# A change to a kernel

A Trainium2 kernel in Tile for eight cores. Each change is traced through the code before it is run; then its result is given, and at the end why.

## The inputs

From the reference program:

~~~python
kernel_name = 'mk_conv_seq_d2_conv_nchw512_r4_034d18'
~~~

The reference program's inputs, by name, type and shape, before any split over the cores:

~~~text
x: bfloat16 [32, 128, 32, 32]
L0_conv_W_theta: bfloat16 [64, 128]
L0_conv_b_theta: bfloat16 [64]
L0_conv_W_phi: bfloat16 [64, 128]
L0_conv_b_phi: bfloat16 [64]
L0_conv_W_fuse: bfloat16 [128, 128]
L0_conv_b_fuse: bfloat16 [128]
L1_conv_gn_w: bfloat16 [128]
L1_conv_gn_b: bfloat16 [128]
L1_conv_q_w: bfloat16 [128, 128]
L1_conv_q_b: bfloat16 [128]
L1_conv_k_w: bfloat16 [128, 128]
L1_conv_k_b: bfloat16 [128]
L1_conv_v_w: bfloat16 [128, 128]
L1_conv_v_b: bfloat16 [128]
L1_conv_p_w: bfloat16 [128, 128]
L1_conv_p_b: bfloat16 [128]
~~~

## The kernel

This version passes the check below.

~~~python
import numpy as np
import concourse.bass as bass
import concourse.tile as tile
from concourse import mybir
from concourse.libnrt import get_dma_mask_from_physical
from concourse.replica_groups import logical_to_physical_core_id
BF = mybir.dt.bfloat16
F32 = mybir.dt.float32
ALU = mybir.AluOpType
ACTF = mybir.ActivationFunctionType
ET = mybir.EngineType
N_CORES = 8
NIMG = 4
C = 128
HW = 1024
NK = HW // 128
EPS = 1e-5
GROUPS = [(0, 3), (3, 3), (6, 2)]
NHALF = 3
LAST_GROUPS = [(0, 2), (2, 2), (4, 1), (5, 1), (6, 1), (7, 1)]
CHUNKS = {3: 2, 2: 4, 1: 8}
def steps_of(groups):
    return [(g, k, CHUNKS[n]) for g, (_, n) in enumerate(groups) for k in range(0, NK, CHUNKS[n])]
SUM_LO, SUM_HI = 2.0 ** -80, 2.0 ** 80
def input_shard_spec():
    return {"x": (("core_a", "core_b", "hbm"), None, None, None)}
def kernel(tc: tile.TileContext, ins: dict, outs: list) -> None:
    nc = tc.nc
    x = ins["x"]
    out = outs[0]
    xv = x.rearrange("n c h w -> n c (h w)")
    ov = out.rearrange("n c h w -> c n (h w)")
    with (
        tc.tile_pool(name="const", bufs=1) as cp,
        tc.tile_pool(name="xp", bufs=1) as xp,
        tc.tile_pool(name="work", bufs=2) as wp,
        tc.tile_pool(name="pp", bufs=4) as pp,
        tc.tile_pool(name="small", bufs=4) as sp,
        tc.psum_pool(name="ps_s", bufs=2) as ps_s,
        tc.psum_pool(name="ps_o", bufs=2) as ps_o,
        tc.psum_pool(name="ps_m", bufs=2) as ps_m,
    ):
        xs = [xp.tile([C, HW], BF, name=f"x{i}") for i in range(NIMG)]
        def ld(eng, name, shape, src):
            t = cp.tile(shape, BF, name=name)
            eng.dma_start(out=t[:], in_=src)
            return t
        col = lambda ap: ap.rearrange("(p o) -> p o", o=1)
        w_th = ld(nc.sync, "w_th", [64, C], ins["L0_conv_W_theta"][:, :])
        w_ph = ld(nc.sync, "w_ph", [64, C], ins["L0_conv_W_phi"][:, :])
        nc.sync.dma_start(out=xs[0][:, 0:512], in_=xv[0][:, 0:512])
        w_fu = ld(nc.sync, "w_fu", [C, C], ins["L0_conv_W_fuse"][:, :])
        nc.sync.dma_start(out=xs[0][:, 512:HW], in_=xv[0][:, 512:HW])
        warm = cp.tile([C, 512], BF, name="warm")
        nc.vector.memset(warm[:], 0.0)
        ident = cp.tile([C, C], BF, name="ident")
        nc.vector.memset(ident[:], 1.0)
        nc.gpsimd.affine_select(out=ident[:], in_=ident[:], compare_op=ALU.is_equal, fill=0.0,
                                base=0, pattern=[[-1, C]], channel_multiplier=1)
        b_th = ld(nc.gpsimd, "b_th", [64, 1], col(ins["L0_conv_b_theta"]))
        b_fu = ld(nc.gpsimd, "b_fu", [C, 1], col(ins["L0_conv_b_fuse"]))
        nc.sync.dma_start(out=xs[1][:], in_=xv[1])
        w_q = ld(nc.sync, "w_q", [C, C], ins["L1_conv_q_w"][:, :])
        w_k = ld(nc.sync, "w_k", [C, C], ins["L1_conv_k_w"][:, :])
        w_v = ld(nc.sync, "w_v", [C, C], ins["L1_conv_v_w"][:, :])
        w_p = ld(nc.sync, "w_p", [C, C], ins["L1_conv_p_w"][:, :])
        gn_w = ld(nc.gpsimd, "gn_w", [C, 1], col(ins["L1_conv_gn_w"]))
        gn_b = ld(nc.gpsimd, "gn_b", [C, 1], col(ins["L1_conv_gn_b"]))
        q_b = ld(nc.gpsimd, "q_b", [C, 1], col(ins["L1_conv_q_b"]))
        v_b = ld(nc.gpsimd, "v_b", [C, 1], col(ins["L1_conv_v_b"]))
        p_b = ld(nc.gpsimd, "p_b", [C, 1], col(ins["L1_conv_p_b"]))
        for i in range(2, NIMG):
            nc.sync.dma_start(out=xs[i][:], in_=xv[i])
        gmat = cp.tile([C, C // 4, 4], F32, name="gmat")
        nc.vector.memset(gmat[:], 0.25)
        nc.gpsimd.affine_select(out=gmat[:], in_=gmat[:], compare_op=ALU.is_ge, fill=0.0,
                                base=0, pattern=[[-4, C // 4], [0, 4]], channel_multiplier=1)
        nc.gpsimd.affine_select(out=gmat[:], in_=gmat[:], compare_op=ALU.is_ge, fill=0.0,
                                base=3, pattern=[[4, C // 4], [0, 4]], channel_multiplier=-1)
        vts = []
        for i in range(3):
            vt = cp.tile([C, NK, C + 1], BF, name=f"vt{i}")
            nc.vector.memset(vt[:, :, C:C + 1], 1.0)
            vts.append(vt)
        ones = cp.tile([C, 1], BF, name="ones")
        nc.vector.memset(ones[:], 1.0)
        mhalf = cp.tile([C, 1], F32, name="mhalf")
        nc.vector.memset(mhalf[:], -0.5)
        gnw_f = cp.tile([C, 1], F32, name="gnw_f")
        gnb_f = cp.tile([C, 1], F32, name="gnb_f")
        bfu_f = cp.tile([C, 1], F32, name="bfu_f")
        def mm(o, l, r, start=True, stop=True, **k):
            return nc.tensor.matmul(o, l, r, start=start, stop=stop, **k)
        def misc(shape, dt=F32):
            return ps_m.tile(shape, dt, name="misc")
        wps = ps_o.tile([C, 512], F32, name="o")
        def busy(n):
            for _ in range(n):
                mm(wps[:, 0:256], warm[:, 0:C], warm[:, 0:256])
        def combined(wl, wr, nm):
            ps = misc([C, C])
            mm(ps[:], wl[:], wr[:])
            t = cp.tile([C, C], BF, name=nm)
            nc.vector.tensor_copy(out=t[:], in_=ps[:])
            return t
        def combined_bias(w, b, nm, add=None):
            ps = misc([C, 1])
            mm(ps[:], w[:], b[:])
            t = cp.tile([C, 1], F32, name=nm)
            if add is None:
                nc.vector.tensor_copy(out=t[:], in_=ps[:])
            else:
                nc.vector.tensor_tensor(out=t[:], in0=ps[:], in1=add[:], op=ALU.add)
            return t
        def transposed(w, nm):
            ps = misc([C, C], BF)
            nc.tensor.transpose(ps[:], w[:], ident[:])
            t = cp.tile([C, C], BF, name=nm)
            nc.vector.tensor_copy(out=t[:], in_=ps[:])
            return t
        L0 = {}
        L1 = {}
        def l1_weights():
            for d, b in ((bfu_f, b_fu), (gnw_f, gn_w), (gnb_f, gn_b)):
                nc.gpsimd.tensor_copy(out=d[:], in_=b[:])
            L1.update(at=combined(w_q, w_k, "at1"), scale=float(C) ** -0.5)
            yield
            L1.update(ab=combined_bias(w_k, q_b, "ab1"))
            wpT = transposed(w_p, "wpT")
            yield
            L1.update(wv=combined(w_v, wpT, "wv1"), bo=combined_bias(wpT, v_b, "bo1", add=p_b))
            yield
        vcnt = [0]
        recips = cp.tile([C, 2 * NIMG, NK], F32, name="recips")
        class Unit:
            def __init__(self, L, layer, i):
                self.L, self.layer, self.i = L, layer, i
                self.groups = LAST_GROUPS if layer == 1 and i == NIMG - 1 else GROUPS
                self.steps = steps_of(self.groups)
                self.vt = vts[vcnt[0] % 3]
                self.n = vcnt[0]
                vcnt[0] += 1
                self.S, self.P, self.O = {}, {}, {}
            def begin(self, src, resid, res):
                self.src, self.resid, self.res = src, resid, res
                self.y = wp.tile([C, HW], BF, name="y", bufs=2)
                self.on = wp.tile([C, NK, C], BF, name="on", bufs=2)
            def prep_y(self, g):
                q0, n = GROUPS[g]
                sl = slice(q0 * 128, (q0 + n) * 128)
                ps = misc([C, n * 128])
                mm(ps[:], self.L["at"][:], self.src[:, sl])
                nc.vector.tensor_scalar(out=self.y[:, sl], in0=ps[:],
                                        scalar1=self.L["ab"][:, 0:1], scalar2=None, op0=ALU.add)
            def prep_v(self, h):
                ps = misc([C, 4, C])
                for j in range(4):
                    k = 4 * h + j
                    mm(ps[:, j, :], self.src[:, k * 128:(k + 1) * 128], self.L["wv"][:])
                nc.vector.tensor_copy(out=self.vt[:, 4 * h:4 * h + 4, 0:C], in_=ps[:])
            def first_y(self):
                w, e = 256, GROUPS[0][1] * 128
                s0, s1 = (ps_s.tile([C, 2, 512], F32, name="s") for _ in range(2))
                mm(s0[:, 0, 0:w], self.L["at"][:], self.src[:, 0:w])
                mm(s1[:, 0, 0:e - w], self.L["at"][:], self.src[:, w:e])
                nc.scalar.activation(self.y[:, 0:w], s0[:, 0, 0:w], ACTF.Identity, bias=self.L["ab"][:, 0:1])
                nc.vector.tensor_scalar(out=self.y[:, w:e], in0=s1[:, 0, 0:e - w],
                                        scalar1=self.L["ab"][:, 0:1], scalar2=None, op0=ALU.add)
            def first_v(self, h):
                ps = misc([C, 2, C])
                for j in range(2):
                    k = 2 * h + j
                    mm(ps[:, j, :], self.src[:, k * 128:(k + 1) * 128], self.L["wv"][:])
                nc.vector.tensor_copy(out=self.vt[:, 2 * h:2 * h + 2, 0:C], in_=ps[:])
            def first_scores(self):
                w = GROUPS[0][1] * 128
                p = pp.tile([C, 2, w], BF, name="p")
                for k in range(2):
                    s = ps_s.tile([C, 2, 512], F32, name="s")[:, 0, 0:w] if k else ps_o.tile([C, w], F32, name="o")[:]
                    mm(s, self.src[:, k * 128:(k + 1) * 128], self.y[:, 0:w])
                    nc.scalar.activation(p[:, k], s, ACTF.Exp, scale=self.L["scale"])
                    self.first_v(k)
                self.P[0] = p
            def scores(self, st):
                g, k0, kn = self.steps[st]
                q0, n = self.groups[g]
                w = n * 128
                s = ps_s.tile([C, 2, 512], F32, name="s")
                for j in range(kn):
                    k = k0 + j
                    o = s[:, j // (kn // 2), (j % (kn // 2)) * w:(j % (kn // 2) + 1) * w]
                    mm(o, self.src[:, k * 128:(k + 1) * 128], self.y[:, q0 * 128:q0 * 128 + w])
                p = pp.tile([C, kn, w], BF, name="p")
                sv = s[:, :, 0:w] if kn == 2 else s[:].rearrange("p a (b w) -> p (a b) w", w=w)
                nc.scalar.activation(p[:], sv, ACTF.Exp, scale=self.L["scale"])
                self.P[st] = p
            def av(self, st, within=None):
                g, k0, kn = self.steps[st]
                q0, n = self.groups[g]
                if k0 == 0:
                    self.O[g] = ps_o.tile([C, n, C + 1], F32, name="o")
                p, o = self.P.pop(st), self.O[g]
                for j in range(kn):
                    k = k0 + j
                    for q in range(n):
                        mm(o[:, q, :], p[:, j, q * 128:(q + 1) * 128], self.vt[:, k, :],
                           start=(k == 0 and q == 0), stop=(k == NK - 1), skip_group_check=True)
                    if within and j == kn * 3 // 4 - 1:
                        within()
                if k0 + kn == NK:
                    self.norm(g)
            def last(self, st, late):
                g, k0, kn = self.steps[st]
                p = self.P.pop(st)
                s = ps_s.tile([C, 2, 512], F32, name="s")
                self.O[g] = o = s[:, 0:1, 0:C + 1]
                for k in range(kn):
                    mm(o[:, 0, :], p[:, k, :], self.vt[:, k, :], start=(k == 0), stop=(k == kn - 1))
                    if k == 1:
                        late()
                self.norm(g)
            def norm(self, g):
                q0, n = self.groups[g]
                o = self.O.pop(g)
                r = recips[:, self.n, q0:q0 + n]
                nc.vector.reciprocal(out=r, in_=o[:, :, C])
                if self.groups is LAST_GROUPS and g >= len(self.groups) - 2:
                    nc.scalar.activation(self.on[:, q0, :], o[:, 0, 0:C], ACTF.Identity, scale=r)
                    return
                nc.vector.tensor_tensor(
                    out=self.on[:, q0:q0 + n, :], in0=o[:, :, 0:C],
                    in1=r.unsqueeze(2).to_broadcast([C, n, C]), op=ALU.mult)
            def post(self, g):
                q0, n = self.groups[g]
                sl = slice(q0 * 128, (q0 + n) * 128)
                t = misc([C, n * 128], BF)
                for q in range(n):
                    nc.tensor.transpose(t[:, q * 128:(q + 1) * 128], self.on[:, q0 + q, :], ident[:])
                nc.vector.scalar_tensor_tensor(
                    out=self.res(g), in0=t[:], scalar=self.L["bo"][:, 0:1], in1=self.resid[:, sl],
                    op0=ALU.add, op1=ALU.add)
                if self.layer == 0:
                    if g == 0:
                        self.st = sp.tile([C, len(self.groups), 6], F32, name="st")
                    nc.vector.bn_stats(out=self.st[:, g, :], in_=self.res(g))
        def group_norm(x1, st):
            mv = sp.tile([C, 2], F32, name="mv")
            nc.vector.bn_aggr(out=mv[:], in_=st[:])
            nc.vector.scalar_tensor_tensor(out=mv[:, 1:2], in0=mv[:, 0:1], scalar=mv[:, 0:1],
                                           in1=mv[:, 1:2], op0=ALU.mult, op1=ALU.add)
            yield
            ps = misc([C, 2])
            mm(ps[:], gmat[:].rearrange("p a b -> p (a b)"), mv[:])
            yield
            g = sp.tile([C, 2], F32, name="g")
            nc.vector.tensor_copy(out=g[:], in_=ps[:])
            nv = sp.tile([C, 1], F32, name="nv")
            nc.vector.scalar_tensor_tensor(out=nv[:], in0=g[:, 0:1], scalar=g[:, 0:1],
                                           in1=g[:, 1:2], op0=ALU.mult, op1=ALU.subtract)
            rs = sp.tile([C, 1], F32, name="rs")
            nc.vector.tensor_scalar(out=nv[:], in0=nv[:], scalar1=0.0, scalar2=-1.0,
                                    op0=ALU.min, op1=ALU.mult)
            nc.vector.tensor_scalar(out=nv[:], in0=nv[:], scalar1=EPS, scalar2=None, op0=ALU.add)
            nc.gpsimd.tensor_tensor(out=rs[:], in0=nv[:], in1=mhalf[:], op=ALU.pow)
            yield
            a = sp.tile([C, 1], F32, name="a")
            nc.vector.tensor_tensor(out=a[:], in0=rs[:], in1=gnw_f[:], op=ALU.mult)
            nb = sp.tile([C, 1], F32, name="nb")
            nc.vector.scalar_tensor_tensor(out=nb[:], in0=g[:, 0:1], scalar=a[:, 0:1],
                                           in1=gnb_f[:], op0=ALU.mult, op1=ALU.subtract)
            h = wp.tile([C, HW], BF, name="h")
            nc.vector.tensor_scalar(out=h[:], in0=x1[:], scalar1=a[:, 0:1], scalar2=nb[:, 0:1],
                                    op0=ALU.mult, op1=ALU.subtract)
            yield h
        x1s = [xp.tile([C, HW], BF, name=f"x1_{i}") for i in range(NIMG)]
        WHOLE = NIMG - 2
        PIECES = [(i, 0, HW) for i in range(WHOLE)]
        PIECES += [(NIMG - 2, q0 * 128, n * 128) for q0, n in GROUPS]
        PIECES += [(NIMG - 1, q0 * 128, 256) for q0 in range(0, NK, 2)]
        HALVED = range(len(PIECES) - NHALF, len(PIECES))
        gather = [xp.tile([C, N_CORES, w], BF, name=f"ga{j}") for j, (_, _, w) in enumerate(PIECES)]
        flag = cp.tile([1, 1], F32, name="flag")
        flags = cp.tile([1, N_CORES, 1], F32, name="flags")
        def check_sums():
            f = sp.tile([C, 2 * NIMG * NK], F32, name="f")
            ok = sp.tile([C, 2 * NIMG * NK], BF, name="ok")
            rv = recips[:].rearrange("p u q -> p (u q)")
            nc.vector.tensor_scalar(out=f[:], in0=rv, scalar1=1.0 / SUM_HI, scalar2=None, op0=ALU.is_ge)
            nc.vector.scalar_tensor_tensor(out=ok[:], in0=rv, scalar=1.0 / SUM_LO, in1=f[:],
                                           op0=ALU.is_le, op1=ALU.mult)
            return ok
        def count(ok):
            ps = misc([1, 2 * NIMG * NK])
            mm(ps[:], ones[:], ok[:])
            nc.vector.tensor_reduce(out=flag[:], in_=ps[:], op=ALU.min, axis=mybir.AxisListType.X)
        with tc.manual_schedule(engines={ET.PE, ET.DVE, ET.Activation, ET.Pool}), \
             tc.collective(replica_groups=[list(range(N_CORES))],
                           shared_outs=[g[:] for g in gather] + [flags[:]], sems=len(PIECES) + NHALF + 2) as cc:
            FAR = {p: len(PIECES) + j for j, p in enumerate(HALVED)}
            LOCAL, FLAG = len(PIECES) + NHALF, len(PIECES) + NHALF + 1
            LATE = len(PIECES) - 2
            def part(t):
                return lambda g: t[:, GROUPS[g][0] * 128:(GROUPS[g][0] + GROUPS[g][1]) * 128]
            def own(u):
                def at(g):
                    q0, n = u.groups[g]
                    for piece, (pi, c0, w) in enumerate(PIECES):
                        if pi == u.i and c0 <= q0 * 128 < c0 + w:
                            return gather[piece][:, 0, q0 * 128 - c0:(q0 + n) * 128 - c0]
                return at
            def send(piece):
                now = piece < LATE
                for arm in tc.SwitchCoreId([ET.Pool, ET.SP] if now else [ET.Pool]):
                    rank, base, dst, masks = routes(arm)
                    if rank == 0:
                        cc.wait_entry_barrier(synchronizes=[gather[piece][:, 1:8, :]])
                        if now:
                            store(piece, masks)
                    else:
                        far = rank >= 4 and piece in FAR
                        cc.remote_dma(gather[piece][:, rank, :], gather[piece][:, 0, :],
                                      remote_sem=cc.sems[FAR[piece] if far else piece],
                                      pid=dst % 8, routing_id=arm.pa.rid,
                                      dma_engine_mask=masks[rank], local_sem=cc.sems[LOCAL])
            def routes(arm):
                rank = arm.logical % 8
                base = arm.logical - rank
                node = arm.pa.node_id
                dst = logical_to_physical_core_id(base, node)
                masks = {r: get_dma_mask_from_physical(logical_to_physical_core_id(base + r, node), dst)
                         for r in range(1, 8)}
                return rank, base, dst, masks
            def store(piece, masks):
                i, c0, w = PIECES[piece]
                halves = [(piece, 0, 4), (FAR[piece], 4, 8)] if piece in FAR else [(piece, 0, 8)]
                for sem, r0, r1 in halves:
                    first = max(r0, 1)
                    total = sum(masks[r].bit_count() for r in range(first, r1))
                    cc.wait_inc(cc.sems[sem], total, acquire=[gather[piece][:, first:r1, :]])
                    nc.sync.dma_start(out=ov.rearrange("c (r i) f -> c r i f", r=8)[:, r0:r1, i, c0:c0 + w],
                                      in_=gather[piece][:, r0:r1, :])
            def finish():
                for arm in tc.SwitchCoreId([ET.Pool, ET.SP]):
                    rank, base, dst, masks = routes(arm)
                    if rank == 0:
                        for piece in range(LATE, len(PIECES)):
                            store(piece, masks)
                    else:
                        cc.wait_inc(cc.sems[LOCAL], len(PIECES) * masks[rank].bit_count(),
                                    acquire_for_writing=[g[:, 0, :] for g in gather], block_collective=True)
            def deliver(u, g):
                q0, n = u.groups[g]
                for piece, (pi, c0, w) in enumerate(PIECES):
                    if pi == u.i and c0 <= q0 * 128 < c0 + w:
                        if (q0 + n) * 128 == c0 + w:
                            send(piece)
            order = [(0, 0), (0, 1), (1, 0), (0, 2), (1, 1), (0, 3), (1, 2), (1, 3)]
            l0 = {}
            def begin(u, h=None):
                if u.layer == 0:
                    u.begin(xs[u.i], xs[u.i], part(x1s[u.i]))
                    l0[u.i] = u
                else:
                    u.begin(h, x1s[u.i], own(u))
            gns = {}
            def norm(u, k):
                if k == 0:
                    gns[u.i] = group_norm(x1s[u.i], l0[u.i].st)
                h = next(gns[u.i])
                if k == 3:
                    begin(u, h)
            def plan(n):
                at, after = ({st: [] for st in range(len(units[n].steps))} for _ in range(2))
                u = units[n]
                if n == 0:
                    w = l1_weights()
                    for st in (2, 3, 4):
                        at[st].append(lambda: next(w))
                else:
                    at[0].append(lambda: u.prep_v(1))
                    at[2 if n in (1, 6, 7) else 3].append(lambda: u.prep_y(2))
                if n + 1 < len(units):
                    nx = units[n + 1]
                    if nx.layer == 0:
                        at[5].append(lambda: begin(nx))
                    elif nx.i in gns:
                        for st, k in ((0, 1), (1, 2), (2, 3)):
                            at[st].append(lambda k=k: norm(nx, k))
                    else:
                        after[1].append(lambda: norm(nx, 0))
                        for st, k in ((3, 1), (3, 2), (4, 3)):
                            at[st].append(lambda k=k: norm(nx, k))
                    at[6].append(lambda: nx.prep_y(0))
                    at[7].append(lambda: nx.prep_v(0))
                    at[8].append(lambda: nx.prep_y(1))
                if n + 2 < len(units) and units[n + 2].layer == 1 and units[n].i != units[n + 2].i:
                    at[9].append(lambda: norm(units[n + 2], 0))
                return at, after
            units = [Unit(L0 if layer == 0 else L1, layer, i) for layer, i in order]
            u0 = units[0]
            busy(11)
            wact = sp.tile([C, 1], F32, name="wact")
            nc.scalar.activation(wact[:], warm[:, 0:1], ACTF.Exp)
            L0.update(at=combined(w_th, w_ph, "at0"), bo=bfu_f, scale=0.125)
            busy(1)
            L0.update(ab=combined_bias(w_ph, b_th, "ab0"))
            u0.begin(xs[0], xs[0], part(x1s[0]))
            l0[0] = u0
            u0.first_y()
            L0["wv"] = transposed(w_fu, "wv0")
            busy(2)
            u0.first_scores()
            u0.scores(1)
            u0.prep_y(1)
            u0.av(0)
            u0.scores(2)
            u0.prep_v(1)
            u0.av(1)
            u0.scores(3)
            u0.prep_y(2)
            pend = []
            for n, u in enumerate(units):
                nxt = units[n + 1] if n + 1 < len(units) else None
                at, after = plan(n)
                NS = len(u.steps)
                for st in range(2 if n == 0 else 0, NS):
                    if st + 2 < NS:
                        u.scores(st + 2)
                    elif nxt is not None:
                        nxt.scores(st + 2 - NS)
                    for f in at[st]:
                        f()
                    def post():
                        if pend and pend[0][2] <= (n, st):
                            pu, pg, _ = pend.pop(0)
                            pu.post(pg)
                            if pu.layer == 1:
                                deliver(pu, pg)
                    if nxt is None and st == NS - 1:
                        u.last(st, post)
                        for g in (len(u.groups) - 2, len(u.groups) - 1):
                            u.post(g)
                        deliver(u, g)
                        break
                    if nxt is not None or st < 2:
                        post()
                    for f in after[st]:
                        f()
                    g, k0, kn = u.steps[st]
                    ending = nxt is None and st >= 2 and pend
                    block = ending and u.groups[pend[0][1]][1] == 1
                    u.av(st, within=post if ending and not block else None)
                    if block and st + 3 <= NS:
                        post()
                    if k0 + kn == NK:
                        lag = 1 if nxt is None and st + 3 < NS else 2
                        pend.append((u, g, (n, st + lag) if st + lag < NS else (n + 1, st + lag - NS)))
            count(check_sums())
            inc = cc.remote_dma_broadcast_einops(flags[:], flag[:], remote_sem=cc.sems[FLAG],
                                                 repeat="R p c -> S p R c")
            finish()
            cc.wait_inc(cc.sems[FLAG], inc, acquire=[flags[:]])
        low = sp.tile([1, 1], F32, name="low")
        bad = sp.tile([1, 1], mybir.dt.int32, name="bad")
        nc.vector.tensor_reduce(out=low[:], in_=flags[:].rearrange("p r c -> p (r c)"), op=ALU.min,
                                axis=mybir.AxisListType.X)
        nc.vector.tensor_scalar(out=bad[:], in0=low[:], scalar1=float(C) - 0.5, scalar2=None, op0=ALU.is_lt)
        cond = nc.values_load(bad[:], min_val=0, max_val=1)
        def safe_layer(L, src, resid, dst):
            y = wp.tile([C, HW], BF, name="y", bufs=2)
            vt = vts[0]
            for h in range(2):
                sl = slice(h * 512, (h + 1) * 512)
                ps = misc([C, 512])
                mm(ps[:], L["at"][:], src[:, sl])
                nc.vector.tensor_scalar(out=y[:, sl], in0=ps[:], scalar1=L["ab"][:, 0:1], scalar2=None,
                                        op0=ALU.add)
                ps = misc([C, 4, C])
                for j in range(4):
                    k = 4 * h + j
                    mm(ps[:, j, :], src[:, k * 128:(k + 1) * 128], L["wv"][:])
                nc.vector.tensor_copy(out=vt[:, 4 * h:4 * h + 4, 0:C], in_=ps[:])
            with tc.For_i(0, HW, 128) as q:
                sl = bass.ds(q, 128)
                yq = sp.tile([C, C], BF, name="yq")
                nc.vector.tensor_copy(out=yq[:], in_=y[:, sl])
                s = ps_s.tile([C, 2, 512], F32, name="s")
                for h in range(2):
                    mm(s[:, h, :], yq[:], src[:, h * 512:(h + 1) * 512])
                m = sp.tile([C, 1], F32, name="m")
                nc.vector.tensor_reduce(out=m[:], in_=s[:], op=ALU.max, axis=mybir.AxisListType.XY)
                nc.vector.tensor_scalar(out=m[:], in0=m[:], scalar1=-L["scale"], scalar2=None, op0=ALU.mult)
                p = pp.tile([C, HW], BF, name="p")
                nc.scalar.activation(p[:], s[:].rearrange("p a b -> p (a b)"), ACTF.Exp,
                                     bias=m[:, 0:1], scale=L["scale"])
                t = misc([C, HW], BF)
                for k in range(NK):
                    nc.tensor.transpose(t[:, k * 128:(k + 1) * 128], p[:, k * 128:(k + 1) * 128], ident[:])
                pt = pp.tile([C, HW], BF, name="p")
                nc.vector.tensor_copy(out=pt[:], in_=t[:])
                o = ps_o.tile([C, C + 1], F32, name="o")
                for k in range(NK):
                    mm(o[:], pt[:, k * 128:(k + 1) * 128], vt[:, k, :], start=(k == 0), stop=(k == NK - 1))
                r = sp.tile([C, 1], F32, name="r")
                nc.vector.reciprocal(out=r[:], in_=o[:, C:C + 1])
                on = sp.tile([C, C], BF, name="on1")
                nc.vector.tensor_scalar(out=on[:], in0=o[:, 0:C], scalar1=r[:, 0:1], scalar2=None, op0=ALU.mult)
                t = misc([C, C], BF)
                nc.tensor.transpose(t[:], on[:], ident[:])
                nc.vector.scalar_tensor_tensor(out=dst[:, sl], in0=t[:], scalar=L["bo"][:, 0:1],
                                               in1=resid[:, sl], op0=ALU.add, op1=ALU.add)
        with tc.If(cond != 0, preferred_fallthrough_block=False):
            res = pp.tile([C, NIMG, HW], BF, name="sres", bufs=1)
            xt = pp.tile([C, HW], BF, name="sx", bufs=1)
            x1t = pp.tile([C, HW], BF, name="sx1", bufs=1)
            x2t = pp.tile([C, HW], BF, name="sx2", bufs=1)
            with tc.For_i(0, NIMG, 1) as i:
                nc.sync.dma_start(out=xt[:], in_=x[bass.ds(i, 1)].rearrange("n c h w -> (n c) (h w)"))
                safe_layer(L0, xt, xt, x1t)
                st = sp.tile([C, 2, 6], F32, name="st2")
                for h in range(2):
                    nc.vector.bn_stats(out=st[:, h, :], in_=x1t[:, h * 512:(h + 1) * 512])
                safe_layer(L1, list(group_norm(x1t, st))[-1], x1t, x2t)
                nc.vector.tensor_copy(out=res[:, bass.ds(i, 1), :], in_=x2t[:].unsqueeze(1))
            ga = wp.tile([C, N_CORES, NIMG * HW], BF, name="safe", bufs=1)
            with tc.collective(replica_groups=[list(range(N_CORES))], shared_outs=[ga[:]], sems=1) as cc:
                inc = cc.remote_dma_broadcast_einops(ga[:], res[:].rearrange("p i f -> p (i f)"),
                                                     remote_sem=cc.sems[0], repeat="R p f -> S p R f")
                cc.wait_inc(cc.sems[0], inc, acquire=[ga[:]])
                nc.sync.dma_start(out=ov, in_=ga[:].rearrange("p r (i f) -> p (r i) f", i=NIMG))
~~~

## The check

Each version is built for the chip and then run in the instruction-level simulator with its race detector on. The run must end, and the outputs must be finite and agree with the reference within bounds. A version can fail by a data race, a semaphore race, a deadlock, NaN or inf, wrong values, a read of memory that it has not written, or a refusal by the build. The simulator fills memory that was never written with NaN and refuses most reads of bytes that still belong to an earlier tile. Tile gives a tile its slot at its first write; tiles of one tag take their slots in the order in which the code first writes them, while other ready work may be reordered; a deadlock over slots is found when the kernel is built. The race detector takes semaphore waits and drains, with what follows from them, as order. Queue order serves between TensorE's matmuls and transposes, except in the row-tile case below; on another engine it does not order a compute instruction's write after an earlier compute instruction's read, whatever the distance. It also counts as data races, when nothing orders them, two engines on one PSUM bank and 32-partition quadrant, reads included; two matmuls from different row tiles of one tiling mode into one bank and quadrant; and two Pool instructions in which different Q7 cores both read or both write the same 16 partitions, the cores being counted from each operand's start partition. A wait on an engine's compute instruction covers its earlier compute instructions. Most reads of SBUF or PSUM bytes last written under another tensor's name are refused, padding included.

## Change 1, to the kernel above

~~~diff
--- before.py
+++ after.py
@@ -18,6 +18,7 @@
 GROUPS = [(0, 3), (3, 3), (6, 2)]
 NHALF = 3
 LAST_GROUPS = [(0, 2), (2, 2), (4, 1), (5, 1), (6, 1), (7, 1)]
+ASIDE = [(0, 1), (0, 1, 2), (0, 1, 2), (0, 1, 2), (0, 1, 2), (0, 1), (0, 1), ()]
 CHUNKS = {3: 2, 2: 4, 1: 8}
 def steps_of(groups):
     return [(g, k, CHUNKS[n]) for g, (_, n) in enumerate(groups) for k in range(0, NK, CHUNKS[n])]
@@ -36,6 +37,7 @@
         tc.tile_pool(name="work", bufs=2) as wp,
         tc.tile_pool(name="pp", bufs=4) as pp,
         tc.tile_pool(name="small", bufs=4) as sp,
+        tc.tile_pool(name="turn", bufs=4) as tp,
         tc.psum_pool(name="ps_s", bufs=2) as ps_s,
         tc.psum_pool(name="ps_o", bufs=2) as ps_o,
         tc.psum_pool(name="ps_m", bufs=2) as ps_m,
@@ -139,17 +141,26 @@
                 self.steps = steps_of(self.groups)
                 self.vt = vts[vcnt[0] % 3]
                 self.n = vcnt[0]
+                self.aside = ASIDE[self.n]
                 vcnt[0] += 1
-                self.S, self.P, self.O = {}, {}, {}
+                self.P, self.O, self.T = {}, {}, {}
             def begin(self, src, resid, res):
                 self.src, self.resid, self.res = src, resid, res
+                if self.layer == 0:
+                    self.st = sp.tile([C, len(self.groups), 6], F32, name="st")
                 self.y = wp.tile([C, HW], BF, name="y", bufs=2)
                 self.on = wp.tile([C, NK, C], BF, name="on", bufs=2)
+            def queries(self, g):
+                q0, n = GROUPS[g]
+                v = self.src[:, q0 * 128:(q0 + n) * 128]
+                if g in self.aside:
+                    return v.rearrange("p (a q i) -> p q a i", a=4, q=n)
+                return v.rearrange("p (q a i) -> p q a i", a=4, q=n)
             def prep_y(self, g):
                 q0, n = GROUPS[g]
                 sl = slice(q0 * 128, (q0 + n) * 128)
                 ps = misc([C, n * 128])
-                mm(ps[:], self.L["at"][:], self.src[:, sl])
+                mm(ps[:], self.L["at"][:], self.queries(g))
                 nc.vector.tensor_scalar(out=self.y[:, sl], in0=ps[:],
                                         scalar1=self.L["ab"][:, 0:1], scalar2=None, op0=ALU.add)
             def prep_v(self, h):
@@ -161,8 +172,9 @@
             def first_y(self):
                 w, e = 256, GROUPS[0][1] * 128
                 s0, s1 = (ps_s.tile([C, 2, 512], F32, name="s") for _ in range(2))
-                mm(s0[:, 0, 0:w], self.L["at"][:], self.src[:, 0:w])
-                mm(s1[:, 0, 0:e - w], self.L["at"][:], self.src[:, w:e])
+                v = self.queries(0)
+                mm(s0[:, 0, 0:w], self.L["at"][:], v[:, 0:2])
+                mm(s1[:, 0, 0:e - w], self.L["at"][:], v[:, 2:3])
                 nc.scalar.activation(self.y[:, 0:w], s0[:, 0, 0:w], ACTF.Identity, bias=self.L["ab"][:, 0:1])
                 nc.vector.tensor_scalar(out=self.y[:, w:e], in0=s1[:, 0, 0:e - w],
                                         scalar1=self.L["ab"][:, 0:1], scalar2=None, op0=ALU.add)
@@ -230,6 +242,29 @@
                 nc.vector.tensor_tensor(
                     out=self.on[:, q0:q0 + n, :], in0=o[:, :, 0:C],
                     in1=r.unsqueeze(2).to_broadcast([C, n, C]), op=ALU.mult)
+                if g in self.aside:
+                    self.turn(g)
+            def turn(self, g):
+                q0, n = self.groups[g]
+                w = 32 * n
+                t = tp.tile([C, 4, w], BF, name="t")
+                nc.vector.transpose(t[:].rearrange("p b (q i) -> p q b i", q=n),
+                                    self.on[:, q0:q0 + n, :].rearrange("p q (b j) -> p q b j", b=4))
+                scr = nc.dram_tensor(f"turn{self.n}_{g}", [C, 4, w], BF, kind="Internal")
+                nc.sync.dma_start(out=scr[:, :, :], in_=t[:])
+                d = tp.tile([C, 4, w], BF, name="d")
+                for b in range(4):
+                    nc.sync.dma_start(out=d[32 * b:32 * b + 32], in_=scr[:, b, :].rearrange("(a j) r -> j a r", a=4))
+                rb = tp.tile([C, 4 * w], F32, name="rb")
+                nc.gpsimd.tensor_tensor(out=rb[:], in0=self.resid[:, q0 * 128:(q0 + n) * 128],
+                                        in1=self.L["bo"][:, 0:1].to_broadcast([C, 4 * w]), op=ALU.add)
+                self.T[g] = d, rb
+            def add(self, g):
+                d, rb = self.T.pop(g)
+                nc.gpsimd.tensor_tensor(out=self.res(g), in0=d[:].rearrange("p a r -> p (a r)"), in1=rb[:],
+                                        op=ALU.add)
+            def stats(self, g):
+                nc.vector.bn_stats(out=self.st[:, g, :], in_=self.res(g))
             def post(self, g):
                 q0, n = self.groups[g]
                 sl = slice(q0 * 128, (q0 + n) * 128)
@@ -240,9 +275,7 @@
                     out=self.res(g), in0=t[:], scalar=self.L["bo"][:, 0:1], in1=self.resid[:, sl],
                     op0=ALU.add, op1=ALU.add)
                 if self.layer == 0:
-                    if g == 0:
-                        self.st = sp.tile([C, len(self.groups), 6], F32, name="st")
-                    nc.vector.bn_stats(out=self.st[:, g, :], in_=self.res(g))
+                    self.stats(g)
         def group_norm(x1, st):
             mv = sp.tile([C, 2], F32, name="mv")
             nc.vector.bn_aggr(out=mv[:], in_=st[:])
@@ -419,6 +452,13 @@
             u0.scores(3)
             u0.prep_y(2)
             pend = []
+            turned = []
+            LAG = 7
+            def due(n, st):
+                while n + 1 < len(units) and st >= len(units[n].steps):
+                    st -= len(units[n].steps)
+                    n += 1
+                return n * 16 + st
             for n, u in enumerate(units):
                 nxt = units[n + 1] if n + 1 < len(units) else None
                 at, after = plan(n)
@@ -436,6 +476,9 @@
                             pu.post(pg)
                             if pu.layer == 1:
                                 deliver(pu, pg)
+                    while turned and turned[0][0] <= n * 16 + st:
+                        _, f = turned.pop(0)
+                        f()
                     if nxt is None and st == NS - 1:
                         u.last(st, post)
                         for g in (len(u.groups) - 2, len(u.groups) - 1):
@@ -452,7 +495,16 @@
                     u.av(st, within=post if ending and not block else None)
                     if block and st + 3 <= NS:
                         post()
-                    if k0 + kn == NK:
+                    if k0 + kn == NK and g in u.aside:
+                        def added(u=u, g=g):
+                            u.add(g)
+                            if u.layer == 1:
+                                deliver(u, g)
+                        turned.append((due(n, st + LAG), added))
+                        if u.layer == 0:
+                            turned.append((due(n, st + LAG + 2), lambda u=u, g=g: u.stats(g)))
+                        turned.sort(key=lambda e: e[0])
+                    elif k0 + kn == NK:
                         lag = 1 if nxt is None and st + 3 < NS else 2
                         pend.append((u, g, (n, st + lag) if st + lag < NS else (n + 1, st + lag - NS)))
             count(check_sums())
~~~

### Trace

1. The diff, hunk by hunk.
   - `ASIDE` names, per unit, the groups that take a new path.
   - A pool `turn` is added with `bufs=4` and tags `t`, `d`, `rb`.
   - `Unit` gains `aside` and `T`; the `st` tile is now created in `begin`.
   - `queries(g)` permutes the moving operand of `prep_y` and `first_y`.
   - `norm` calls `turn` for aside groups: a DVE transpose, a DRAM scratch, one DMA out, four DMAs in, and a Pool add into `rb`.
   - `add` (Pool) writes `self.res(g)`; `stats` (DVE) writes `st[:, g, :]`.
   - `post` no longer creates `st`.
   - The main loop gains `turned`, `LAG = 7`, `due`, and a drain of `turned`; an aside group skips `pend`.

2. Does the new layout put each query back in its column? A DVE transpose works in 32x32 blocks, so `t[32a+j, b, q*32+i] = on[32a+i, q, 32b+j]`. The four loads give `d[32b+j, a, r]` from `scr[32a+j, b, r]`, so channel 32b+j holds column a*32n + q*32 + i. `"p (a q i) -> p q a i"` takes query (q, 32a+i) from source column a*32n + q*32 + i, the same number. For n=3, a=1, q=2, i=5, both give 96+64+5=165. Unit 7 has an empty `ASIDE` entry, so its plain order still suits `LAST_GROUPS`. The mapping agrees.

3. Are the operands legal? Pool reads `resid`, `bo`, `d` and `rb`, all in SBUF, and writes SBUF. In `first_y`, `v[:, 0:2]` has 2*4*32=256 columns and `v[:, 2:3]` has 128, matching `s0` and `s1`. The transpose is SBUF to SBUF in bf16. These close.

4. Does `turn` fit? Per partition `t` and `d` take 768 bytes each and `rb` 1536, so 3072*4 = 12288. The other pools, rounding tiles up to 32 bytes: const 11904; xp 8192+8192+65536=81920; work 4096*3+65536=77824; pp 8192+8192+6144=22528; small about 1408*4=5632. The sum is 199808, and with `turn` 212096. The Trainium skill's SBUF page gives about 208 KiB usable, which is 212992. A few hundred bytes remain, so it fits narrowly.

5. Can the `turn` slots run out? A unit has 4+4+2=10 steps, with groups ending at steps 3, 7 and 9. An aside group waits 7 steps for `add`, so about three are open at once, against 4 slots. This closes.

6. Is the scratch round trip ordered? `scr` is written by one SP DMA and read by four. The DMA page says two DMAs on one queue are not ordered and that the completion semaphore is what orders them. The printed lines contain no explicit wait; the framework traces dependencies, but the printed lines do not show how it treats a raw `nc.dram_tensor`. This stays a possible race, not a certain one.

7. When do the statistics of unit 0 get written? Unit 0 is (layer 0, image 0), with `ASIDE[0] = (0, 1)`.
   - Group 0 ends at st=3: `add` at `due(0, 10)` = (1,0), `stats` at `due(0, 12)` = (1,2).
   - Group 1 ends at st=7: `add` at `due(0, 14)` = (1,4), `stats` at `due(0, 16)` = (1,6).
   - Group 2 goes through `pend`, due at (1,1); `post` writes `st[:, 2, :]` there.

8. When are they read? `plan` is unchanged. Could n=0 schedule unit 2's norm? Its last test needs `units[n].i != units[n + 2].i`, which is 0 != 0, so no. In `plan(1)`, `nx` is unit 2 = (1, 0), not in `gns`, so `after[1].append(lambda: norm(nx, 0))`. At n=1, st=1 that runs `group_norm(x1s[0], l0[0].st)` up to its first yield, including `nc.vector.bn_aggr(out=mv[:], in_=st[:])`.
   In program order, only `st[:, 2, :]` has been written by then. `st[:, 0, :]` comes at st=2 and `st[:, 1, :]` at st=6.

9. Could scheduling repair that? The block is `tc.manual_schedule` with DVE included, and a later writer is traced as a write after the read, not as its producer. `st` comes from tag `st`, used here for the first time, so no earlier statistics occupy its bytes. Twelve of the eighteen floats per partition that `bn_aggr` reads are unwritten on every schedule.

10. Is a second read early too? `norm(nx, 3)` is in `at[4]` of n=1 and reads all of `x1[:]` for `h`. The drain of `turned` follows the `at[st]` loop, so group 1's `add` at (1,4) is issued after it. Columns 384 to 767 of `x1_0` are unwritten at that read as well.

11. Middle units. Unit 1 feeds unit 4, whose norm starts at n=2, st=9. Its group 2 ends at (1,9), with stats due at `due(1, 18)` = (2,8), one step earlier. Unit 3 feeds unit 6 at n=4, st=9, with stats due at (4,8). Those are in time.

12. The last layer 0 unit. Unit 5 feeds unit 7. At n=5 both images are 3, so the early start is again excluded and `after[1]` of n=6 reads `st`. Unit 5's group 0 stats come at (6,2) and group 1's at (6,6). The fault of step 8 repeats.

13. Delivery for image 2: piece 2 is sent when `add` runs for group 0 of unit 6 at (7,0), piece 4 at (7,1) through `post`, and piece 3 at (7,4). Each send follows its writer, so nothing new arises here.

14. Weighing. The scratch ordering of step 6 is only possible, and the space of step 4 closes. Steps 8 and 10 are certain: `bn_aggr` for image 0 consumes statistics that no instruction has written. The never-written bytes are NaN in the simulator, so a report of NaN is the nearest alternative label, but the fault itself is the early read. The forecast is a failure by a read of unwritten memory, at the first group norm.

Verdict before the run: it reads memory that it has not written, or goes out of bounds (chance of passing: 4 in 100).

### Result

The version read memory that it had not written, or went out of bounds.

~~~text
concourse.bass_interp.WorkerFailure: Worker process crashed during simulation: 1 (exit code 1), 2 (exit code 1), 3 (exit code 1), 4 (exit code 1), 5 (exit code 1), 6 (exit code 1), 7 (exit code 1), 8 (exit code 1)
Worker 1 raised RuntimeError: Attempt to read data for sbuf tensor st_224 (id: 54) accessed memory that's partially uninitialized
(The other workers' errors are in this exception's `raised`, and on stderr.)
~~~

## Trying a fix

Steps 7, 8, 10 and 12 found it: `st_224`, partly uninitialized, is likely unit 0's `st`, read by `bn_aggr` at (1,1) before stats at (1,2) and (1,6). Group 1 cannot turn in time in units 0 and 5; group 0 needs stats one step sooner.

~~~diff
--- before.py
+++ after.py
@@ -19,5 +19,5 @@
 NHALF = 3
 LAST_GROUPS = [(0, 2), (2, 2), (4, 1), (5, 1), (6, 1), (7, 1)]
-ASIDE = [(0, 1), (0, 1, 2), (0, 1, 2), (0, 1, 2), (0, 1, 2), (0, 1), (0, 1), ()]
+ASIDE = [(0,), (0, 1, 2), (0, 1, 2), (0, 1, 2), (0, 1, 2), (0,), (0, 1), ()]
 CHUNKS = {3: 2, 2: 4, 1: 8}
 def steps_of(groups):
@@ -503,5 +503,5 @@
                         turned.append((due(n, st + LAG), added))
                         if u.layer == 0:
-                            turned.append((due(n, st + LAG + 2), lambda u=u, g=g: u.stats(g)))
+                            turned.append((due(n, st + LAG + 1), lambda u=u, g=g: u.stats(g)))
                         turned.sort(key=lambda e: e[0])
                     elif k0 + kn == NK:
~~~

In units 0 and 5, group 0 is added at step 0 of the next unit with stats at step 1; groups 1 and 2 are posted at steps 9 and 1. All precede `after[1]`, and `h` is made at step 4. `queries` follows `aside`, so columns still agree. Tile sizes stay; fewer `turn` slots are used. The remaining risk is a race on the DRAM scratch or a delivery fault that the crash hid; passing is likelier. Chance of passing: 80 in 100.

The patched version passed the check.

The run confirms that the early read is gone and that the DRAM round trip passes the check; no chip ran it. The patch cures the fault but gives up 2 of 18 turned groups. No run tested either hunk alone. "Group 1 cannot turn in time" holds for `LAG = 7`, not for every lag: `add` and `stats` by step 1 of the next unit would do. "Fewer `turn` slots are used" is false: `bufs=4` stays, fewer groups turn.

## Why change 1 failed

The rule comes from the check: most reads of memory not yet written are refused, `bn_aggr`'s here among them, and a writer later in the code does not supply an earlier reader.

In the starting kernel groups 0 and 1 of unit 0 went through `pend` with lag 2, so their statistics came at steps 5 and 9 of unit 0, before `after[1]` of unit 1. Change 1 moved them to steps 2 and 6 of unit 1, after the `bn_aggr` that `after[1]` issues at step 1.

A chip would be harmed too (not run): by the code's order `bn_aggr` is issued before those `bn_stats`, so it takes leftover bytes and the group norm is wrong.

The trace in hindsight. The forecast was right, and steps 7 and 8 decided it. The items of step 4 do add up to 212096 bytes, and the build, which came before the failing run's simulation, settles the space doubt.

Step 10's second early read follows from the code, but the run stopped before showing it. The patched version lacks it, since group 1 of units 0 and 5 is back on `post`, ahead of the read that makes `h`. Step 12's repeat for unit 5 is likewise gone.

Step 6 rested on unprinted treatment of the raw `nc.dram_tensor`. The patched version keeps that round trip, so the check accepts it; nothing is settled for a chip.

To carry over. When a change defers the producer of a value by a fixed number of steps in a hand-ordered schedule, compute the deferred step for every unit and compare it with the earliest consumer, above all the units whose consumer follows by the shortest distance.
